# A change to a kernel

A Trainium2 kernel in raw Bass. Each change is traced through the code before it is run; then its result is given, and at the end why.

## The inputs

From the reference program:

~~~python
kernel_name = 'mk_macaron_d2_jaxref_r8_3e36d1'
~~~

The reference program's inputs, by name, type and shape:

~~~text
L0_attn_x: float32 [8, 256, 128]
L0_attn_Wqkv: float32 [384, 128]
L0_attn_Wout: float32 [128, 128]
L0_attn_bout: float32 [128]
L0_ffn_gate_w: float32 [128, 8]
L0_ffn_w1: float32 [8, 128, 512]
L0_ffn_w2: float32 [8, 512, 128]
L1_attn_W_q: float32 [128, 128]
L1_attn_b_q: float32 [128]
L1_attn_W_k: float32 [128, 128]
L1_attn_b_k: float32 [128]
L1_attn_W_v: float32 [128, 128]
L1_attn_b_v: float32 [128]
L1_attn_W_o: float32 [128, 128]
L1_attn_b_o: float32 [128]
L1_attn_rel_k_table: float32 [5, 8]
L1_attn_rel_v_table: float32 [5, 8]
L1_ffn_gate_W: float32 [8, 128]
L1_ffn_w1_e: float32 [8, 128, 512]
L1_ffn_w3_e: float32 [8, 128, 512]
L1_ffn_w2_e: float32 [8, 512, 128]
L1_ffn_w1_s: float32 [8, 128, 64]
L1_ffn_w3_s: float32 [8, 128, 64]
L1_ffn_w2_s: float32 [8, 64, 128]
~~~

## The kernel

This version passes the check below. Parts that the changes do not touch are left out, as marked.

~~~python
from contextlib import ExitStack
import numpy as np
import concourse.bass as bass
from concourse import mybir
FP32 = mybir.dt.float32
BF16 = mybir.dt.bfloat16
FP32R = mybir.dt.float32r
I32 = mybir.dt.int32
U32 = mybir.dt.uint32
ALU = mybir.AluOpType
ACT = mybir.ActivationFunctionType
AX = mybir.AxisListType
P = 128
B, S, D = 8, 256, 128
TPB = S // P
T = B * TPB
# ... lines 17 to 22 left out
TOP = 2
# ... lines 24 to 31 left out
CAP = 2 * S // E
H, HD = 16, 8
# ... lines 34 to 36 left out
class Net:
    def __init__(self, nc, ctx):
# ... lines 39 to 60 left out
        self.best = self.sb("best8", [B * E, 8])
# ... lines 62 to 71 left out
        views, at = {}, 0
# ... lines 73 to 90 left out
class Landed:
    def __init__(self, net, name, many):
        self.sem, self.base = net.shared(name)
        net.counts[name] = self.base + 16 * many
    def at(self, n):
        return self.base + 16 * n
class Chain:
    def __init__(self, eng, sem, base=0):
        self.eng, self.sem, self.base, self.n = eng, sem, base, 0
    def __call__(self, ins):
        ins.then_inc(self.sem, 1)
        self.n += 1
        return self.base + self.n
    def then_wait(self, ins):
        self.eng.wait_ge(self.sem, self(ins))
class Tally:
    def __init__(self, net, name, per, turns=B):
        self.sem, self.base = net.shared(name)
        self.new = self.base == 0
        self.per = per
        net.counts[name] = self.base + turns * per
    def prime(self, eng):
        if self.new:
            eng.sem_inc(self.sem, 1)
    def at(self, n, k):
        return n * self.per + (self.base + k + 1)
class Spread:
    def __init__(self, net, name):
        self.net = net
# ... lines 120 to 123 left out
    def vector(self, dve, g):
        net, v = self.net, self.net.nc.vector
# ... lines 126 to 136 left out
        at = slice(g * GROUP, (g + 1) * GROUP)
        v.tensor_scalar_add(net.vareps[:, at], net.mv[:, at, 1], EPS).then_inc(self.var_ready, 1)
    def gpsimd(self, pool):
        net = self.net
        for g in range(T // GROUP):
            pool.wait_ge(self.var_ready, g + 1)
            at = slice(g * GROUP, (g + 1) * GROUP)
# ... lines 144 to 147 left out
class Front:
    def __init__(self, net, name, gate_w, loaded, normed, split=False):
        self.net, self.gate_w, self.loaded, self.normed, self.split = net, gate_w, loaded, normed, split
# ... lines 151 to 157 left out
        self.exps = Tally(net, "front_exps", 1, 1)
        if split:
            self.lower = Tally(net, "front_lower", T // GROUP, 1)
    def vector(self, dve, chain, between=lambda g: None):
        net, v = self.net, self.net.nc.vector
        def lower(g):
            at = slice(g * GROUP * P, (g + 1) * GROUP * P)
# ... lines 165 to 185 left out
        dve.wait_ge(self.exps.sem, self.exps.at(0, 1))
# ... lines 187 to 190 left out
    def scalar(self, act, between=lambda g: None):
        net, nc = self.net, self.net.nc
        width = GROUP * P
        for g in range(T // GROUP):
            between(g)
            act.wait_ge(self.xnT_psum.sem, self.xnT_psum.at(0, g + 1))
            at = slice(g * width, (g + 1) * width)
# ... lines 198 to 202 left out
        nc.scalar.activation(net.prob[:, :, :], net.logit[:, :, :], ACT.Exp).then_inc(self.exps.sem, 1)
    def tensor(self, pe):
        net, nc = self.net, self.net.nc
# ... lines 206 to 221 left out
def normalise(net, dst, t):
    at = slice(t, t + 1) if isinstance(t, int) else bass.ds(t, 1)
    return net.nc.vector.tensor_scalar(dst, net.x[:, at, :].rearrange("p a d -> p (a d)"), net.mv[:, at, 0],
                                       net.rstd[:, at], ALU.subtract, ALU.mult)
class ExpertChoice:
    def __init__(self, net, name, gate_w, w1, w2, loaded):
        self.net, self.w1, self.w2 = net, w1, w2
        self.before = net.ready
# ... lines 230 to 238 left out
        pairs = B // 2
# ... lines 240 to 253 left out
        net.ready = (self.added.sem, self.added.at(pairs, 0))
    def turns(self, eng, prepare, experts):
        prepare(0)
        with eng.Fori(0, B // 2 - 1) as i:
            experts(i, True)
        experts(B // 2 - 1, False)
    def vector(self, dve):
        net, v = self.net, self.net.nc.vector
# ... lines 262 to 265 left out
        for t in (self.front.xn, self.front.logit, self.router_steps, self.picked, self.routed, self.prepared,
                  self.split_steps, self.selector,
                  self.spread, self.summed, self.added):
            t.prime(dve)
        chain = Chain(dve, self.router_steps.sem, self.router_steps.at(0, 0))
        self.front.vector(dve, chain)
        by_half = net.gate[:, :, :].rearrange("p t e -> p (t e)").rearrange("p (a n e) -> p n a e", a=TPB, n=B)
        chain.then_wait(v.tensor_copy(by_half, net.prob[:, :, :].rearrange("p (n a) e -> p n a e", a=TPB)))
        dve.wait_ge(self.probT_psum.sem, self.probT_psum.at(0, 1))
        chain.then_wait(v.tensor_copy(net.probT[:, :], net.bank[7][0:B * E, 256:512]))
# ... lines 276 to 287 left out
        for k, dst in enumerate((net.gate, net.pos)):
            src = net.bank[7][:, k * T * E:(k + 1) * T * E].rearrange("p (a n e) -> p n a e", a=TPB, n=B)
# ... lines 290 to 293 left out
        def prepare_tile(i, q):
            t = i * 4 + q
            at = slice(t, t + 1) if isinstance(t, int) else bass.ds(t, 1)
# ... lines 297 to 308 left out
        def select(i):
            dve.wait_ge(self.bcast.sem, self.bcast.at(i, 0))
            at = slice(i, i + 1) if isinstance(i, int) else bass.ds(i, 1)
# ... lines 312 to 323 left out
        def add(i, e):
# ... lines 325 to 327 left out
            for q in range(4):
                t = i * 4 + q
                at = slice(t, t + 1) if isinstance(t, int) else bass.ds(t, 1)
# ... lines 331 to 337 left out
        def experts(i, more):
# ... lines 339 to 350 left out
            at = slice(i * 4, i * 4 + 4) if isinstance(i, int) else bass.ds(i * 4, 4)
# ... lines 352 to 356 left out
    def scalar(self, act):
        net, nc = self.net, self.net.nc
        for t in (self.front.xnT, self.front.exps, self.xgT, self.hidden, self.ycopied):
            t.prime(act)
# ... lines 361 to 384 left out
    def tensor(self, pe):
        net, nc, mm = self.net, self.net.nc, self.net.nc.tensor.matmul
        if not self.before:
            pe.wait_ge(net.const, 4)
        for t in (self.front.xnT_psum, self.front.logits, self.probT_psum, self.turned, self.gathered, self.bcast,
                  self.up, self.down, self.combined):
            t.prime(pe)
# ... lines 392 to 394 left out
        for tt in range(TPB):
            ins = nc.tensor.transpose(net.bank[7][0:B * E, 256 + tt * P:256 + (tt + 1) * P],
                                      pr[:, tt * B * E:(tt + 1) * B * E], net.ident[:, :])
        ins.then_inc(self.probT_psum.sem, 1)
        pe.wait_ge(self.picked.sem, self.picked.at(0, 1))
        for k, src in enumerate((net.gateT, net.posT)):
            for tt in range(TPB):
                ins = nc.tensor.transpose(net.bank[7][:, (k * TPB + tt) * B * E:(k * TPB + tt + 1) * B * E],
                                          src[:, tt * P:(tt + 1) * P], net.ident[0:B * E, 0:B * E])
# ... lines 404 to 436 left out
        def combine(i, e):
# ... lines 438 to 440 left out
            for tt in range(TPB):
                for b in range(2):
                    rows = slice(CAP * b, CAP * (b + 1))
# ... lines 444 to 458 left out
def choice_buffers(net):
    rows, pairs = B * E, B // 2
# ... lines 461 to 464 left out
    net.shared_upper = net.late_rounded[:, net.choice_at + CHOICE_WORDS - 2 * F:]
    net.rowsels = v["row_selectors"].rearrange("r (i m) -> r i m", i=pairs)
    net.rowsel, net.posTb, net.posT = v["row_selector"], v["pick_number_T_bf16"], v["pick_number_T"]
    net.probT, net.leftT, net.gateT = v["prob_T"], v["left_T"], v["gate_T"]
    net.pos = v["pick_number"].rearrange("p (t e) -> p t e", e=E)
    net.y = v["pick_results"].rearrange("p (a d) -> p a d", a=2)
    net.xnq = net.prod2[:, :, :, :].rearrange("p a b d -> p (a b) d")
    net.pick = net.xnT_upper.rearrange("p (q e k) -> p q e k", q=4, e=E)
    parts = net.xnT_lower[:, 0:2 * 4 * D].rearrange("p (i q d) -> p i q d", i=2, q=4)
    net.xnq_upper, net.xnq_lower = parts[:, 0], parts[:, 1]
    third = net.choice_at // 3
    net.back = net.late[:, third:2 * third].rearrange("p (a k) -> p a k", a=4)
    net.xgT = net.late[:, 2 * third:3 * third].rearrange("p (e b k) -> p e b k", e=E, b=2)
    net.numbers = net.sb("numbers_row", [P, CAP])
    net.number_col = net.sb("numbers_column", [P, 1])
    net.choice_steps = net.sem("choice_constants_steps")
    net.choice_const = net.sem("choice_constants_ready")
def choice_constants(net, pool):
    g = net.nc.gpsimd
    g.iota(net.numbers[:, :], [[1, CAP]], base=1, channel_multiplier=0, allow_small_or_imprecise_dtypes=True)
    g.memset(net.rowsels[:, :, :], 1.0).then_inc(net.choice_steps, 1)
    g.iota(net.number_col[:, :], [[0, 1]], base=1, channel_multiplier=1,
# ... lines 487 to 492 left out
    for i in range(B // 2):
        part = view[:, i * E:(i + 1) * E, :, :]
        ins = g.affine_select(out=part, in_=part, compare_op=ALU.is_equal, fill=0.0, base=-2 * E * i,
                              pattern=[[-1, E], [-E, 2], [0, CAP]], channel_multiplier=1)
# ... lines 497 to 500 left out
    at = BLOCKS * ROW
    net.rows = v["block_rows"][:, 0:T * TOP * ROW].rearrange("p (t k w) -> p t k w", t=T, k=TOP)
    net.back_rows = v["block_rows"][:, 0:T * TOP * D].rearrange("p (t k d) -> p t k d", t=T, k=TOP)
    net.block_rows = v["block_rows"].rearrange("p (b w) -> p b w", b=BLOCKS)
    net.block_T = net.late_rounded[:, at:at + 4 * P].rearrange("p (i s k) -> p i s k", i=2, s=2)
    net.results = net.xnT[:, 0:SLOTS * D].rearrange("p (s d) -> p s d", s=SLOTS)
    net.hidden = net.hid[:, 0].rearrange("p (s f) k -> p s (f k)", s=2)
    net.hiddenT = net.hid[:, 1].rearrange("p (s f) k -> p s f k", s=2)
    net.place = net.sb("row_places", [P, T, TOP], U32)
    net.chosen = net.sb("chosen_bf16", [P, T, E], BF16)
    net.blocks = net.sb("blocks_by_expert", [P, E])
    net.block_end = net.sb("block_ends", [P, E])
    net.expert_of = net.sb("expert_of_block", [1, BLOCKS], I32)
    net.before_it = net.sb("tokens_before", [P, P], BF16)
    net.every = net.sb("tokens_all", [P, P], BF16)
    net.resume = net.sb("scan_resume", [P, E, T])
    net.block_sizes = net.sb("block_sizes", [P, T])
    net.block_numbers = net.sb("block_numbers", [1, BLOCKS])
    net.empty_row = net.sb("empty_row", [P, ROW])
    net.token_steps = net.sem("token_constants_steps")
    net.token_const = net.sem("token_constants_ready")
def token_constants(net, pool):
# ... lines 523 to 527 left out
    g.iota(net.block_sizes[:, :], [[P, T]], base=0, channel_multiplier=0, allow_small_or_imprecise_dtypes=True)
    g.iota(net.block_numbers[:, :], [[1, BLOCKS]], base=0, channel_multiplier=0,
           allow_small_or_imprecise_dtypes=True).then_inc(net.token_steps, 1)
    pool.wait_ge(net.token_steps, 1)
    g.affine_select(out=net.before_it[:, :], in_=net.before_it[:, :], compare_op=ALU.is_ge, fill=0.0, base=-1,
                    pattern=[[1, P]], channel_multiplier=-1)
    g.memset(net.resume[:, :, 0], 0.0)
    g.memset(net.empty_row[:, D:D + 1].bitcast(I32), NOWHERE).then_inc(net.token_const, 1)
class TokenChoice:
    def __init__(self, net, name, gate_w, whole, lower, upper, loaded):
        self.net, self.loaded = net, loaded
        (self.w1, self.w3, self.w2), self.lower = whole, lower
        self.uppers = upper
        self.before = net.ready
# ... lines 542 to 550 left out
        self.units = [("shared", t) for t in range(T)] + [("routed", b) for b in range(BLOCKS)]
        n = len(self.units)
# ... lines 553 to 575 left out
        net.ready = (self.added.sem, self.added.at(1, 0))
# ... lines 577 to 595 left out
    def sync(self, sp):
        net = self.net
        sp.wait_ge(self.sent.sem, self.sent.at(T * TOP))
        blocks = self.sorted_rows.rearrange("(b p) w -> p b w", p=P)
        for n in range(FETCHES):
            at = slice(n * FETCH, (n + 1) * FETCH)
            sp.dma_start(net.block_rows[:, at, :], blocks[:, at, :]).then_inc(self.fetched[n].sem, 16)
        for slot, landed in enumerate(self.returned):
            sp.wait_ge(landed.sem, landed.at(len(range(slot, BLOCKS, SLOTS))))
        results = self.result_rows.rearrange("(t p k) d -> p t (k d)", p=P, k=TOP)
        for g, landed in enumerate(self.back):
            at = slice(g * GROUP, (g + 1) * GROUP)
            sp.dma_start(net.back_rows[:, at, :, :].rearrange("p t k d -> p t (k d)"), results[:, at, :]
                         ).then_inc(landed.sem, 16)
    def vector(self, dve):
        net, v = self.net, self.net.nc.vector
# ... lines 612 to 615 left out
        for t in (self.front.xn, self.front.lower, self.front.logit, self.router_steps, self.selected, self.placed,
                  self.experts, self.gated, self.out, self.rows_lower, self.added):
            t.prime(dve)
# ... lines 619 to 636 left out
        def out(i):
            kind, n = self.units[i]
# ... lines 639 to 651 left out
        for i in range(len(self.units) + 1):
            if i + 1 < len(self.units):
# ... lines 654 to 660 left out
        for g in range(groups):
            at = slice(g * GROUP, (g + 1) * GROUP)
# ... lines 663 to 668 left out
    def add_back(self, dve, g, steps):
        net, at = self.net, slice(g * GROUP, (g + 1) * GROUP)
# ... lines 671 to 674 left out
    def token_choice(self, dve, chain):
        net, v = self.net, self.net.nc.vector
# ... lines 677 to 720 left out
        after = net.v[0:1, :, :, :].rearrange("p a b d -> p (a b d)")[:, 0:BLOCKS * E].rearrange("p (n e) -> p n e", e=E)
        chain.then_wait(v.tensor_tensor(after, net.block_numbers[:, :].unsqueeze(2).to_broadcast([1, BLOCKS, E]),
                                        net.block_end[0:1, :].unsqueeze(1).to_broadcast([1, BLOCKS, E]), ALU.is_ge))
# ... lines 724 to 727 left out
    def gpsimd(self, pool):
        net, g = self.net, self.net.nc.gpsimd
        self.numbered.prime(pool)
        self.front.spread.gpsimd(pool)
        g.iota(net.rows[:, :, :, D:D + 1].bitcast(I32).rearrange("p t k w -> p t (k w)"), [[TOP * P, T], [1, TOP]],
               base=0, channel_multiplier=TOP).then_inc(self.numbered.sem, 1)
        for n in range(T // GROUP):
            at = slice(n * GROUP, (n + 1) * GROUP)
# ... lines 736 to 754 left out
    def scalar(self, act):
        net, nc = self.net, self.net.nc
        for t in (self.front.xnT, self.front.exps, self.act, self.hidT, self.rows_upper):
            t.prime(act)
        if self.splits:
            self.weights_upper.prime(act)
# ... lines 761 to 783 left out
        for i in range(len(self.units) + 1):
            if i >= 1:
                hidden_T(i - 1)
            if i + 1 < len(self.units):
# ... lines 788 to 791 left out
    def tensor(self, pe):
        net, nc, mm = self.net, self.net.nc, self.net.nc.tensor.matmul
        if not self.before:
            pe.wait_ge(net.const, 4)
        for t in (self.front.xnT_psum, self.front.logits, self.counted, self.up, self.turned, self.down, self.rowsT):
            t.prime(pe)
# ... lines 798 to 809 left out
        def halves(w, i):
            kind, n = self.units[i]
# ... lines 812 to 816 left out
        def up(i):
            kind, n = self.units[i]
            pe.wait_ge(self.gated.sem, self.gated.at(0, max(i - 1, 0)))
            if kind == "shared":
                high, low = (part[:, n * P:(n + 1) * P] for part in (net.xnT_upper, net.xnT_lower))
# ... lines 822 to 847 left out
        def down(i):
            kind, n = self.units[i]
# ... lines 850 to 861 left out
        for i in range(len(self.units) + 1):
            if i + 1 < len(self.units):
                up(i + 1)
            ahead = i + 2 - self.first_block
            if 0 <= ahead < BLOCKS:
                read_expert(ahead)
                turn_rows(ahead)
            if i >= 1:
                down(i - 1)
            if i < len(self.units):
                turn_hidden(i)
VS = 32
ST = 64
MASKED = slice(51, 58)
SPLIT_Q = ((0, 3), (3, 2), (5, 1))
SPLIT_K = ((0, 0, 2, 3), (0, 5, 1, 1), (1, 1, 2, 3), (2, 2, 1, 1))
SCALE = float(HD) ** -0.5
class Attention:
    def __init__(self, net, name, rel, w):
        self.net, self.name, self.rel, self.w = net, name, rel, w
        self.before = net.ready
        self.pairs = ((0, 0), (1, 0), (1, 1)) if rel else ((0, 0), (1, 1))
        self.units = [(qt, kt, u) for qt, kt in self.pairs for u in range(2)]
        nu = len(self.units)
        self.units_first = sum(1 for qt, _, _ in self.units if qt == 0)
        self.spread = Spread(net, name)
        self.xn = Tally(net, "attn_xn", 1)
        self.xnT_psum = Tally(net, "attn_xnT_psum", 1)
        self.xnT = Tally(net, "attn_xnT", 1)
        self.proj = Tally(net, "attn_proj", 2)
        self.proj_read = Tally(net, "attn_proj_read", 2)
        self.parts = Tally(net, "attn_parts", 1)
        self.stacks = Tally(net, "attn_stacks", 1)
        self.stackT = Tally(net, "attn_stackT", 4)
        self.stackTm = Tally(net, "attn_stackTm", 2)
        self.qkT = Tally(net, "attn_qkT", 4)
        self.a_scored = Tally(net, "attn_a_scored", nu)
        self.amax = Tally(net, "attn_amax", nu)
        self.mparts = Tally(net, "attn_mparts", 1)
# ... lines 901 to 906 stand in the diff
        self.attended = Tally(net, "attn_attended", 2)
        self.oT_psum = Tally(net, "attn_oT_psum", 1)
        self.oT = Tally(net, "attn_oT", 1)
        self.y = Tally(net, "attn_y", 1)
        self.added = Tally(net, "attn_added", 1)
        self.biased = Tally(net, "attn_biased", 1)
        self.front_steps = Tally(net, "attn_front_steps", 13 if rel else 6)
        self.max_steps = Tally(net, "attn_max_steps", 8 if rel else 6)
        self.back_steps = Tally(net, "attn_back_steps", 9 if rel else 5)
        self.vready = Tally(net, "attn_vready", 1)
        self.pvT = Tally(net, "attn_pvT", 2)
        self.pv_tokens = Tally(net, "attn_pv_tokens", 2)
        net.ready = (self.added.sem, self.added.at(B, 0))
    def permute(self, copy, dst, src, back=False):
        if self.rel:
            return copy(dst[:, 0:S], src[:, 0:S])
        for tt in range(TPB):
            runs = ((slice(tt * P, tt * P + 120), slice(tt * 120, tt * 120 + 120)),
                    (slice(tt * P + 120, tt * P + 128), slice(240 + tt, 255 + tt, 2)))
            for patched, natural in runs:
                to, fro = (natural, patched) if back else (patched, natural)
                ins = copy(dst[:, to], src[:, fro])
        return ins
    def turns(self, eng, first, step):
        first()
        with eng.Fori(0, B // 2 - 1) as i:
            step(i * 2, 0, True, True)
            step(i * 2 + 1, 1, True, True)
        step(B - 2, 0, True, False)
        step(B - 1, 1, False, False)
    def vector(self, dve):
        net, v = self.net, self.net.nc.vector
        if self.before:
            dve.wait_ge(*self.before)
        for t in (self.xn, self.proj_read, self.parts, self.stacks, self.amax, self.mparts, self.special, self.attended,
                  self.added, self.vready, self.front_steps, self.max_steps, self.back_steps):
            t.prime(dve)
        self.spread.vector(dve, 0)
        if self.rel:
            v.memset(net.qs[:, :, :, :, MASKED].rearrange("p b t h s -> p (b t h) s"), 0.0)
        self.spread.wait(dve, 0)
        def normalise(n):
            dve.wait_ge(self.xnT_psum.sem, self.xnT_psum.at(n, 0))
            for tt in range(TPB):
                t = n * TPB + tt
                at = slice(t, t + 1) if isinstance(t, int) else bass.ds(t, 1)
# ... lines 953 to 955 left out
        def project(n, b, tt, chain):
            dve.wait_ge(self.proj.sem, self.proj.at(n, tt + 1))
            main, shifted = net.bank[4], net.bank[5]
            if self.rel:
# ... lines 960 to 967 left out
        def split(n, b, chain, between=lambda: None, then=lambda: None):
            dve.wait_ge(self.proj_read.sem, self.proj_read.at(n, 2))
            chain.then_wait(v.tensor_copy(net.part[:, 0], net.qk[:, :, :]))
            chain.then_wait(v.tensor_tensor(net.rest[:, :, :], net.qk[:, :, :], net.part[:, 0], ALU.subtract))
            between()
            chain.then_wait(v.tensor_copy(net.part[:, 1], net.rest[:, :, :]))
            chain.then_wait(v.tensor_tensor(net.rest[:, :, :], net.rest[:, :, :], net.part[:, 1], ALU.subtract))
            v.tensor_copy(net.part[:, 2], net.rest[:, :, :]).then_inc(self.parts.sem, 1)
# ... lines 976 to 978 left out
            for tt in range(TPB):
                slots = net.qs[:, b, tt, :, 0:48].rearrange("p h (s d) -> p h s d", d=HD)
                for i, (first, many) in enumerate(SPLIT_Q):
                    q = net.part[:, i, tt, 0:D].rearrange("p (h d) -> p h d", d=HD).unsqueeze(2)
                    v.tensor_copy(slots[:, :, first:first + many, :], q.to_broadcast([P, H, many, HD]))
                slots = net.ks[:, tt, :, 0:48].rearrange("p h (s d) -> p h s d", d=HD)
                for i, first, many, step in SPLIT_K:
                    k = net.part[:, i, tt, D:2 * D].rearrange("p (h d) -> p h d", d=HD).unsqueeze(2)
                    ins = v.tensor_copy(slots[:, :, first:first + (many - 1) * step + 1:step, :],
                                        k.to_broadcast([P, H, many, HD]))
            ins.then_inc(self.stacks.sem, 1)
        def special_scores(n, b, chain):
            if not self.rel:
# ... lines 992 to 1001 left out
        def special_values(n, b, chain):
            sp = net.sp[:, b]
            dve.wait_ge(self.pspecial.sem, self.pspecial.at(n, 1))
            if self.rel:
                for tt in range(TPB):
                    v2 = net.kv2[:, b, tt, :, D:2 * D].rearrange("p b (h d) -> p b h d", d=HD)
                    ins = v.tensor_tensor(net.prod2[:, tt, :, :].rearrange("p b (h d) -> p b h d", d=HD), v2,
                                          sp[:, tt, :, :].unsqueeze(3).to_broadcast([P, 2, H, HD]), ALU.mult)
# ... lines 1010 to 1015 left out
        def largest(n, a):
            qt, kt, u = self.units[a]
            dve.wait_ge(self.a_scored.sem, self.a_scored.at(n, a + 1))
            out = net.mx[:, int(kt != qt), qt, :].rearrange("p (j r) -> p r j", r=2)[:, :, 4 * u:4 * u + 4]
            v.reduce_max(out, net.scores[:, 0].rearrange("p r (j k) -> p r j k", j=4), AX.X).then_inc(self.amax.sem, 1)
        def maximum(n, b, chain):
            dve.wait_ge(self.amax.sem, self.amax.at(n, len(self.units)))
            m = net.mx[:, 0, :, :]
            sp = net.sp[:, b]
            if self.rel:
# ... lines 1026 to 1037 left out
            if self.rel:
                ins = v.tensor_tensor(sp, sp, net.mneg[:, :, :].unsqueeze(2).to_broadcast([P, TPB, 2, H]), ALU.add)
# ... lines 1040 to 1042 left out
        def finish(n, qt, chain):
            dve.wait_ge(self.pv_tokens.sem, self.pv_tokens.at(n, qt + 1))
            pv = net.bank[6 + qt].rearrange("p (h s) -> p h s", s=VS)
            den = net.den[:, qt, :]
            chain.then_wait(v.tensor_tensor(den, pv[:, :, HD], net.spsum[:, qt, :], ALU.add))
            chain.then_wait(v.reciprocal(den, den))
            o = net.att[:, qt, :].rearrange("p (h d) -> p h d", d=HD)
            src = pv[:, :, 0:HD]
            if self.rel:
                chain.then_wait(v.tensor_tensor(o, src, net.prod2[:, qt, 0, :].rearrange("p (h d) -> p h d", d=HD),
                                                ALU.add))
                src = o
            v.tensor_tensor(o, src, den.unsqueeze(2).to_broadcast([P, H, HD]),
                            ALU.mult).then_inc(self.attended.sem, 1)
        def add(n):
            dve.wait_ge(self.y.sem, self.y.at(n, 1))
            dve.wait_ge(self.biased.sem, self.biased.at(n, 1))
            at = slice(n * TPB, (n + 1) * TPB) if isinstance(n, int) else bass.ds(n * TPB, TPB)
# ... lines 1061 to 1089 left out
        def project_and_maximise(n, b, with_max=True, with_front=True, then=lambda: None):
            most = len(self.units)
            if with_front:
                front = chain_of(self.front_steps, n + 1)
            maxima = iter(range(most))
            def some(many):
                for _ in range(many if with_max else 0):
                    largest(n, next(maxima))
            some(1)
            if with_front:
                project(n + 1, 1 - b, 0, front)
            some(1)
            if with_front:
                project(n + 1, 1 - b, 1, front)
                split(n + 1, 1 - b, front, lambda: some(1), lambda: some(int(most > 4)))
                some(1)
                special_scores(n + 1, 1 - b, front)
                assert front.n == self.front_steps.per, front.n
            for a in maxima if with_max else ():
                largest(n, a)
            then()
            if with_max:
                longest = chain_of(self.max_steps, n)
                maximum(n, b, longest)
                assert longest.n == self.max_steps.per, longest.n
        def step(n, b, with_max, with_front):
            back = chain_of(self.back_steps, n)
            if with_front:
                normalise(n + 2)
            special_values(n, b, back)
            project_and_maximise(n + 1, 1 - b, with_max, with_front, lambda: finish(n, 0, back))
            if with_max:
                values(n + 1, 1 - b)
            finish(n, 1, back)
            assert back.n == self.back_steps.per, back.n
            add(n)
        self.turns(dve, first, step)
# ... lines 1127 to 1139 stand in the diff
            t.prime(act)
        def normed(n):
            act.wait_ge(self.xnT_psum.sem, self.xnT_psum.at(n, 1))
            self.permute(nc.scalar.copy, net.xnTb[:, 1:1 + S], net.bank[4][:, 0:S]).then_inc(self.xnT.sem, 1)
        def stacked(n, b, groups):
            for g in groups:
                dst = (net.qT[:, 0], net.kT[:, b, 0], net.qT[:, 1], net.kT[:, b, 1])[g]
                act.wait_ge(self.stackT.sem, self.stackT.at(n, g + 1))
                nc.scalar.copy(dst.rearrange("p j t -> p (j t)"), net.bankb[4 + g % 2]).then_inc(self.qkT.sem, 1)
        def shifted_queries(n):
            for tt in range(TPB):
                act.wait_ge(self.stackTm.sem, self.stackTm.at(n, tt + 1))
                nc.scalar.copy(net.qTm[:, tt].rearrange("p j t -> p (j t)"), net.bankb[6 + tt]
                               ).then_inc(self.qTb.sem, 1)
        def special(n, b):
            act.wait_ge(self.special.sem, self.special.at(n, 1))
            sp = net.sp[:, b] if self.rel else net.sp[:, b, :, 0, :]
            nc.scalar.activation(sp, sp, ACT.Exp).then_inc(self.pspecial.sem, 1)
        def exponentials(n):
            for i in range(len(self.units)):
                act.wait_ge(self.b_scored.sem, self.b_scored.at(n, i + 1))
                act.wait_ge(self.pv.sem, self.pv.at(n, max(i - 1, 0)))
                nc.scalar.activation(net.pT[:, i % 2, :, :], net.scores[:, 1], ACT.Exp).then_inc(self.exps.sem, 1)
                if i == self.units_first:
                    by_head(n, 0)
            by_head(n, 1)
        def by_head(n, qt):
            act.wait_ge(self.pv.sem, self.pv.at(n, (self.units_first, len(self.units))[qt]))
            nc.scalar.copy(net.pvT[:, qt, :], net.bank[6 + qt]).then_inc(self.pvT.sem, 1)
        def turned(n):
            act.wait_ge(self.oT_psum.sem, self.oT_psum.at(n, 1))
            self.permute(nc.scalar.copy, net.oT[:, :], net.bank[0][:, 0:S], back=True).then_inc(self.oT.sem, 1)
        def first():
            for n in range(2):
                normed(n)
                stacked(n, n, range(4))
# ... lines 1176 to 1185 left out
    def tensor(self, pe):
        net, nc, mm = self.net, self.net.nc, self.net.nc.tensor.matmul
        w = self.w
        nu = len(self.units)
        pe.wait_ge(net.att_const, 1)
        pe.wait_ge(*w["loaded"])
        for t in (self.xnT_psum, self.proj, self.stackT, self.stackTm, self.a_scored, self.b_scored, self.pv,
                  self.pv_tokens, self.oT_psum, self.y):
            t.prime(pe)
        def score(slot, left, right, u, mask):
# ... lines 1196 to 1201 left out
            for jj in range(4):
                for r in range(2):
                    rows = slice(64 * r, 64 * r + 64)
# ... lines 1205 to 1214 left out
        def project(n, tt):
# ... lines 1216 to 1219 left out
            if self.rel:
                ins = mm(net.bank[5][:, 0:2 * D], net.xnTb[:, tt * P:(tt + 1) * P], w["qkv"][:, D:3 * D],
                         start=True, stop=True)
            ins.then_inc(self.proj.sem, 1)
        def turn_stack(src, bank):
            for j in range(H // 2):
                ins = nc.tensor.transpose(bank[:, j * P:(j + 1) * P],
                                          src[:, 2 * j:2 * j + 2, :].rearrange("p h s -> p (h s)"), net.identb[:, :])
            return ins
        def stacks(n, b, groups):
            for g in groups:
                if g == 0:
                    pe.wait_ge(self.stacks.sem, self.stacks.at(n, 1))
                    pe.wait_ge(self.proj_read.sem, self.proj_read.at(n, 2))
                if g >= 2:
                    pe.wait_ge(self.qkT.sem, self.qkT.at(n, g - 1))
                src = (net.qs[:, b, 0], net.ks[:, 0], net.qs[:, b, 1], net.ks[:, 1])[g]
                turn_stack(src, net.bankb[4 + g % 2]).then_inc(self.stackT.sem, 1)
        def query_scores(n, b, a):
            qt, kt, u = self.units[a]
            if a == 0:
                pe.wait_ge(self.qkT.sem, self.qkT.at(n, 4))
                if not (isinstance(n, int) and n == 0):
                    pe.wait_ge(self.added.sem, self.added.at(n - 1, 0))
            pe.wait_ge(self.amax.sem, self.amax.at(n, a))
            score(0, net.qT[:, qt], net.kT[:, b, kt], u, w["mask"][kt == qt]).then_inc(self.a_scored.sem, 1)
        def key_scores(n, b, i):
            qt, kt, u = self.units[i]
            if i == 0:
                pe.wait_ge(self.qTb.sem, self.qTb.at(n, 2))
            pe.wait_ge(self.exps.sem, self.exps.at(n, i))
            score(1, net.kT[:, b, kt], net.qTm[:, qt], u, w["maskT"][kt == qt]).then_inc(self.b_scored.sem, 1)
        def shifted_queries(n, b):
            pe.wait_ge(self.mparts.sem, self.mparts.at(n, 1))
            pe.wait_ge(self.attended.sem, self.attended.at(n, 0))
            for tt in range(TPB):
                turn_stack(net.qs[:, b, tt], net.bankb[6 + tt]).then_inc(self.stackTm.sem, 1)
        def values(n, b, i):
            qt, kt, u = self.units[i]
# ... lines 1259 to 1264 stand in the diff
                    h = 2 * (4 * u + jj) + r
                    rows, cols = slice(32 * (h % 4), 32 * (h % 4) + VS), slice(h // 4 * P, (h // 4 + 1) * P)
                    ins = mm(net.bank[6 + qt][rows, cols], net.vaug[:, kt, h, :],
                             net.pT[:, i % 2, r, jj * P:(jj + 1) * P], start=(first and jj < 2),
                             stop=(kt == qt and u == 1 and jj >= 2), skip_group_check=True)
            ins.then_inc(self.pv.sem, 1)
        def by_token(n, qt):
            pe.wait_ge(self.pvT.sem, self.pvT.at(n, qt + 1))
            for c in range(H // 4):
                ins = nc.tensor.transpose(net.bank[6 + qt][:, c * P:(c + 1) * P], net.pvT[:, qt, c * P:(c + 1) * P],
                                          net.ident[:, :])
            ins.then_inc(self.pv_tokens.sem, 1)
        def turn_attended(n):
            pe.wait_ge(self.attended.sem, self.attended.at(n, 2))
            for tt in range(TPB):
                ins = nc.tensor.transpose(net.bank[0][:, tt * P:(tt + 1) * P], net.att[:, tt, :], net.ident[:, :])
            ins.then_inc(self.oT_psum.sem, 1)
        def output(n):
            pe.wait_ge(self.oT.sem, self.oT.at(n, 1))
            for tt in range(TPB):
                y = net.bank[1][:, tt * D:(tt + 1) * D]
                ins = mm(y, net.oT[:, tt * P:(tt + 1) * P], w["out"], start=True, stop=True)
            ins.then_inc(self.y.sem, 1)
        def first():
            turn_normed(0)
            project(0, 0)
            project(0, 1)
            stacks(0, 0, range(4))
            turn_normed(1)
            for a in range(nu):
                query_scores(0, 0, a)
                if a < TPB:
                    project(1, a)
            stacks(1, 1, range(4))
            shifted_queries(0, 0)
        def step(n, b, with_max, with_front):
# ... lines 1301 to 1329 left out
def attention_buffers(net):
    sb = net.sb
    net.xnTb = sb("normed_T_batch", [P, 1 + S])
# ... lines 1333 to 1335 left out
    net.qk = v["q_k"].rearrange("p (t c) -> p t c", t=TPB)
    net.part = v["bf16_parts"].rearrange("p (i t c) -> p i t c", i=3, t=TPB)
    net.rest = v["split_rest"].rearrange("p (t c) -> p t c", t=TPB)
    net.prod = v["special_products"].rearrange("p (t a d) -> p t a d", t=TPB, a=2)
    net.xnT_lower = lower[:, 0:T * P]
    net.vaug = sb("v_and_one", [P, TPB, H, VS])
    net.pvT = net.hid[:, 1].rearrange("p a b -> p (a b)").rearrange("p (a b) -> p a b", a=2)
    net.v = sb("v_tokens", [P, 2, TPB, D])
    net.prod2 = sb("special_values", [P, TPB, 2, D])
    net.spsum = sb("special_sum", [P, TPB, H])
    net.kv2, upper = net.sb_twice("kv_self_and_previous", [P, 2, TPB, 2, 2 * D])
    net.xnT_upper = upper[:, :, :, :, :].rearrange("p a b c d -> p (a b c d)")
    net.sp = sb("special_scores", [P, 2, TPB, 2, H])
    net.mx = sb("score_max", [P, 2, TPB, H])
    net.mneg = sb("minus_max", [P, TPB, H])
    net.mrest = sb("minus_max_rest", [P, TPB, H])
    net.qs = sb("q_stack", [P, 2, TPB, H, ST], BF16)
    net.ks = sb("k_stack", [P, TPB, H, ST], BF16)
    net.qT = net.hid[:, 0].rearrange("p a b -> p (a b)").bitcast(BF16).rearrange("p (t u k) -> p t u k", t=TPB, k=P)
    stacks = TPB * (H // 2) * P // 2
    net.late, net.late_rounded = net.sb_twice("stacks_and_choice", [P, 3 * stacks + CHOICE_WORDS])
    net.qTm = net.late[:, 0:stacks].bitcast(BF16).rearrange("p (t u k) -> p t u k", t=TPB, k=P)
    net.kT = net.late[:, stacks:3 * stacks].bitcast(BF16).rearrange("p (b t u k) -> p b t u k", b=2, t=TPB, k=P)
    net.choice_at = 3 * stacks
    net.pT = net.xnT[:, :].rearrange("p (a b k) -> p a b k", a=2, b=2)
    net.den = sb("softmax_sum", [P, TPB, H])
    net.att = sb("attended_tokens", [P, TPB, D])
    net.oT = sb("attended_T", [P, S])
    net.add_far = sb("add_far", [P, 3 * D])
    net.add_self = sb("add_self", [P, 2 * D])
    net.add_prev = sb("add_prev", [P, 2 * D])
    net.first_row = sb("first_row_mask", [P, 1])
    net.short_row = sb("short_patch_rows", [P, 1])
    net.causal = sb("causal_masks", [P, 4, P], BF16)
    net.member = sb("patch_members", [7, P])
    net.bias = sb("biases_everywhere", [P, 3 * D])
    net.table = sb("rel_tables_everywhere", [P, 2, 3, HD])
    net.patchsum = net.sem("patch_members_multiplied")
    net.made = net.sem("attention_constants_steps")
    net.att_const = net.sem("attention_constants_ready")
    net.biases = net.sem("biases_loaded")
def attention_constants(net, block_gpsimd):
    g, pool = net.nc.gpsimd, block_gpsimd
    chain = Chain(pool, net.made)
    for t, value in ((net.xnTb[:, 0:1], 0.0), (net.vaug[:, :, :, :], 0.0),
                     (net.qs[:, :, :, :, :].rearrange("p b t h s -> p (b t h s)"), 0.0),
                     (net.ks[:, :, :, :], 0.0), (net.first_row[:, :], 0.0),
                     (net.short_row[:, :], 0.0), (net.causal[:, :, :], 0.0), (net.member[:, :], 1.0)):
# ... lines 1384 to 1387 left out
    for i, (base, sign) in enumerate(((S // 2 - 2, 1), (-2, 1), (S // 2 - 2, -1), (-2, -1))):
        g.affine_select(out=net.causal[:, i, :], in_=net.causal[:, i, :], compare_op=ALU.is_ge, fill=NEG,
                        base=base, pattern=[[-sign, P]], channel_multiplier=sign)
    g.affine_select(out=net.first_row[:, :], in_=net.first_row[:, :], compare_op=ALU.is_ge, fill=NEG, base=-1,
                    pattern=[[0, 1]], channel_multiplier=1)
    g.affine_select(out=net.short_row[:, :], in_=net.short_row[:, :], compare_op=ALU.is_ge, fill=NEG, base=-120,
                    pattern=[[0, 1]], channel_multiplier=1)
    whole = net.member[:, 0:120].rearrange("p (b i r) -> p b i r", b=3, r=2)
    g.affine_select(out=whole, in_=whole, compare_op=ALU.is_equal, fill=0.0, base=0,
                    pattern=[[-2, 3], [0, 20], [-1, 2]], channel_multiplier=1)
    chain.then_wait(g.affine_select(out=net.member[:, 120:128], in_=net.member[:, 120:128], compare_op=ALU.is_equal,
                                    fill=0.0, base=-6, pattern=[[0, 8]], channel_multiplier=1))
    pool.wait_ge(net.biases, 9 * 16)
    far = net.add_far
    chain.then_wait(g.tensor_scalar(far[:, 0:D], net.bias[:, 0:D], SCALE, None, ALU.mult))
    for kv in range(2):
        b = net.bias[:, (1 + kv) * D:(2 + kv) * D].rearrange("p (h d) -> p h d", d=HD)
        for row, dst in ((0, far[:, (1 + kv) * D:(2 + kv) * D]), (1, net.add_prev[:, kv * D:(kv + 1) * D]),
                         (2, net.add_self[:, kv * D:(kv + 1) * D])):
            ins = g.tensor_tensor(dst.rearrange("p (h d) -> p h d", d=HD), b,
                                  net.table[:, kv, row, :].unsqueeze(1).to_broadcast([P, H, HD]), ALU.add)
# ... lines 1409 to 1411 left out
def attention_mask(net, dve):
# ... lines 1413 to 1415 left out
    patches = net.bank[0][:, 0:7]
    for tt in range(TPB):
        v.tensor_copy(net.ks[:, tt, :, MASKED], patches.unsqueeze(1).to_broadcast([P, H, 7]))
        for b in range(2):
            ins = v.tensor_scalar(net.qs[:, b, tt, :, MASKED], patches.unsqueeze(1).to_broadcast([P, H, 7]), -1.0,
                                  -NEG, ALU.add, ALU.mult)
    ins.then_inc(net.att_const, 1)
def attention_mask_members(net, pe):
    pe.wait_ge(net.made, 2)
    net.nc.tensor.transpose(net.bank[0][:, 0:7], net.member[:, :], net.ident[0:7, 0:7]).then_inc(net.patchsum, 1)
def build(nc, x, l0_qkv, l0_out, l0_bout, l1_q, l1_k, l1_v, l1_bq, l1_bk, l1_bv, l1_out, l1_bout, rel_k, rel_v,
          l0_gate, l0_w1, l0_w2, l1_gate, l1_w1, l1_w3, l1_w2, l1_s1, l1_s3, l1_s2, out, stages=range(6)):
    with ExitStack() as ctx:
        net = Net(nc, ctx)
        l0_gate_sb = net.sb("l0_gate_w", [P, E])
        l0_w1_sb, w1_upper = net.sb_twice("l0_w1", [P, E, F])
        l0_w2_sb, w3_upper = net.sb_twice("l0_w2", [P, E, FT, D])
        l1_gate_sb = net.sb("l1_gate_w", [P, E])
        l1_w1_sb, w1_lower = net.sb_twice("l1_w1", [P, NE, F])
        l1_w3_sb, w3_lower = net.sb_twice("l1_w3", [P, NE, F])
        l1_w2_sb = net.sb("l1_w2", [P, NE, FT, D])
        l0_loaded = net.sem("l0_weights_loaded")
        l1_loaded = net.sem("l1_weights_loaded")
        net.gates_loaded = (net.sem("router_weights_loaded"), 2 * 16)
        stored = net.sem("stored")
        net.wqkv0 = net.sb("l0_wqkv", [P, 3 * D])
        net.wqkv1 = net.sb("l1_wqkv", [P, 3 * D])
        l0_wout = net.sb("l0_wout", [P, D])
        l1_wout = net.sb("l1_wout", [P, D])
        l0_bias = net.sb("l0_bout", [P, D])
        l1_bias = net.sb("l1_bout", [P, D])
        att_loaded = net.sem("attention_weights_loaded")
        attention_buffers(net)
        choice_buffers(net)
        token_buffers(net)
        l1_upper = ((w1_upper, w3_upper[:, :, :, :].rearrange("p e f d -> p e (f d)")), net.shared_upper)
        patched = dict(qkv=net.wqkv0[:, :], out=l0_wout[:, :], bias=l0_bias[:, :], loaded=(att_loaded, 4 * 16),
# ... lines 1453 to 1459 stand in the diff
        def l1_ffn(name):
            made.append(TokenChoice(net, name, l1_gate_sb[:, :], (l1_w1_sb, l1_w3_sb, l1_w2_sb),
                                    (w1_lower, w3_lower), l1_upper, (l1_loaded, 6 * 16)))
        for stage in stages:
            if stage in (0, 2):
                l0_ffn(f"l0_ffn_{stage}")
            if stage in (1, 4):
                made.append(Attention(net, f"attn_{stage}", stage == 4, causal if stage == 4 else patched))
            if stage in (3, 5):
                l1_ffn(f"l1_ffn_{stage}")
        first_attention = next((stage for stage in made if isinstance(stage, Attention)), None)
        block = ctx.enter_context(nc.Block())
        @block.sync
        def _(sp):
            for g, loaded in enumerate(net.xload):
                at = slice(g * GROUP, (g + 1) * GROUP)
                sp.dma_start(net.x[:, at, :], x.rearrange("b (a p) d -> p (b a) d", p=P)[:, at, :]).then_inc(loaded, 16)
            second = lambda w: w.rearrange("e (f p) d -> p (e f) d", p=P).rearrange("p (e f) d -> p e f d", e=E)
            sp.dma_start(l0_gate_sb[:, :], l0_gate).then_inc(net.gates_loaded[0], 16)
            sp.dma_start(l1_gate_sb[:, :], l1_gate).then_inc(net.gates_loaded[0], 16)
            sp.dma_start(l0_w1_sb[:, :, :], l0_w1.rearrange("e d f -> d e f")).then_inc(l0_loaded, 16)
            sp.dma_start(l0_w2_sb[:, :, :, :], second(l0_w2)).then_inc(l0_loaded, 16)
            row = lambda b: b.rearrange("(a n) -> a n", a=1)
            sp.dma_start(net.wqkv0[:, :], l0_qkv).then_inc(net.biases, 16)
            for i, w in enumerate((l1_q, l1_k, l1_v)):
                sp.dma_start(net.wqkv1[:, i * D:(i + 1) * D], w).then_inc(net.biases, 16)
            for i, b in enumerate((l1_bq, l1_bk, l1_bv)):
                sp.dma_start(net.bias[:, i * D:(i + 1) * D], row(b).to_broadcast([P, D])).then_inc(net.biases, 16)
            for i, t in enumerate((rel_k, rel_v)):
                sp.dma_start(net.table[:, i, :, :].rearrange("p r d -> p (r d)"),
                             row(t.rearrange("r d -> (r d)")[0:3 * HD]).to_broadcast([P, 3 * HD])
                             ).then_inc(net.biases, 16)
            sp.dma_start(l0_wout[:, :], l0_out).then_inc(att_loaded, 16)
            sp.dma_start(l1_wout[:, :], l1_out).then_inc(att_loaded, 16)
            sp.dma_start(l0_bias[:, :], row(l0_bout).to_broadcast([P, D])).then_inc(att_loaded, 16)
            sp.dma_start(l1_bias[:, :], row(l1_bout).to_broadcast([P, D])).then_inc(att_loaded, 16)
# ... lines 1496 to 1510 left out
        def _(pool):
# ... lines 1512 to 1514 left out
            nc.gpsimd.affine_select(out=net.ident[:, :], in_=net.ident[:, :], compare_op=ALU.is_equal, fill=0.0,
                                    base=0, pattern=[[-1, P]], channel_multiplier=1).then_inc(net.const, 1)
# ... lines 1517 to 1546 left out
def kernel(**inputs):
# ... lines 1548 to 1556 left out
    out = nc.dram_tensor("out_x", (B, S, D), FP32, kind="ExternalOutput").ap()
# ... lines 1558 to 1560 left out
~~~

## The check

Each version is built for the chip and then run in the instruction-level simulator with its race detector on. The run must end, and the outputs must be finite and agree with the reference within bounds. A version can fail by a data race, a semaphore race, a deadlock, NaN or inf, wrong values, a read of memory that it has not written, or a refusal by the build. The simulator fills memory that was never written with NaN and refuses most reads of bytes that still belong to an earlier tile.

## Change 1, to the kernel above

~~~diff
--- before.py
+++ after.py
@@ -901,6 +901,8 @@
         self.qTb = Tally(net, "attn_qTb", 2)
         self.b_scored = Tally(net, "attn_b_scored", nu)
         self.exps = Tally(net, "attn_exps", nu)
+        self.diagonal = [i for i, (qt, kt, u) in enumerate(self.units) if rel and qt == kt]
+        self.cleared = Tally(net, "attn_cleared", max(len(self.diagonal), 1))
         self.pv = Tally(net, "attn_pv", nu)
         self.special = Tally(net, "attn_special", 1)
         self.pspecial = Tally(net, "attn_pspecial", 1)
@@ -1127,13 +1129,24 @@
     def gpsimd(self, pool):
         net, g = self.net, self.net.nc.gpsimd
         self.biased.prime(pool)
+        if self.diagonal:
+            self.cleared.prime(pool)
         self.spread.gpsimd(pool)
         pool.wait_ge(*self.w["loaded"])
-        for n in range(B):
+        def bias(n):
             xt = net.x[:, n * TPB:(n + 1) * TPB, :]
             pool.wait_ge(self.xn.sem, self.xn.at(n, 1))
             g.tensor_tensor(xt, xt, self.w["bias"].unsqueeze(1).to_broadcast([P, TPB, D]),
                             ALU.add).then_inc(self.biased.sem, 1)
+        bias(0)
+        for n in range(B):
+            if n + 1 < B:
+                bias(n + 1)
+            for i in self.diagonal:
+                pool.wait_ge(self.exps.sem, self.exps.at(n, i + 1))
+                part = net.pT[:, i % 2].rearrange("p r (j k) -> p (r j) k", k=P)
+                g.affine_select(out=part, in_=part, compare_op=ALU.is_ge, fill=0.0, base=-2,
+                                pattern=[[0, H // 2], [1, P]], channel_multiplier=-1).then_inc(self.cleared.sem, 1)
     def scalar(self, act):
         net, nc = self.net, self.net.nc
         for t in (self.xnT, self.qkT, self.qTb, self.exps, self.pspecial, self.pvT, self.oT):
@@ -1259,6 +1272,8 @@
             if i == 0:
                 pe.wait_ge(self.vready.sem, self.vready.at(n, 1))
             pe.wait_ge(self.exps.sem, self.exps.at(n, i + 1))
+            if i in self.diagonal:
+                pe.wait_ge(self.cleared.sem, self.cleared.at(n, self.diagonal.index(i) + 1))
             first = i == 0 or self.units[i - 1][0] != qt
             for jj in range(4):
                 for r in range(2):
@@ -1453,7 +1468,7 @@
                        mask=(None, None), maskT=(None, None))
         causal = dict(qkv=net.wqkv1[:, :], out=l1_wout[:, :], bias=l1_bias[:, :], loaded=(att_loaded, 4 * 16),
                       mask=((slice(P - 1, P), net.causal[:, 0, P - 1:P]), (slice(0, P), net.causal[:, 1, :])),
-                      maskT=((slice(0, 1), net.causal[:, 2, 0:1]), (slice(0, P), net.causal[:, 3, :])))
+                      maskT=((slice(0, 1), net.causal[:, 2, 0:1]), None))
         made = []
         def l0_ffn(name):
             made.append(ExpertChoice(net, name, l0_gate_sb[:, :], l0_w1_sb, l0_w2_sb, (l0_loaded, 2 * 16)))
~~~

### Trace

1. The diff by hunk.
 - `Attention.__init__`: adds the list `self.diagonal` and the Tally `cleared` on shared name "attn_cleared", per = `max(len(self.diagonal), 1)`.
 - `gpsimd`: primes `cleared` only if `self.diagonal`; the bias add becomes `bias(n)`, issued one batch ahead; an in-place `affine_select` on `net.pT[:, i % 2]` is added per diagonal unit, after an `exps` wait, and increments `cleared`.
 - `tensor`, `values`: an added PE wait on `cleared` for diagonal units.
 - `build`: the causal `maskT` diagonal entry becomes `None`.

2. The unit lists. For stage 1, `rel` is False, pairs are ((0,0),(1,1)), nu = 4, and `if rel and qt == kt` gives `diagonal = []`. For stage 4, pairs are (0,0),(1,0),(1,1), nu = 6, and `diagonal = [0, 1, 4, 5]`. So `cleared.per` is 1 in stage 1 and 4 in stage 4.

3. Mask geometry. `causal[:, 3]` was built with base -2, sign -1, so pattern [[1, P]] and channel_multiplier -1: NEG where k - p - 2 < 0. The new select keeps where -2 - p + k >= 0. On the transposed scores p is the key and k the query, so both drop the same entries. Do the other dims fit? `net.xnT` viewed "p (a b k)" with T*P = 2048 gives k = 512 = 4*128; "p r (j k) -> p (r j) k" gives [128, 8, 128], and the pattern is [[0, 8], [1, 128]]. The shapes agree.

4. Operand legality: `pT` is a view of `net.xnT`, which the PE reads as a moving operand and `exponentials` writes, so it lies in SBUF. Pool may read and write SBUF. Each Q7 core touches its own 16 partitions, in place, so no cross-core dependence arises here.

5. Could unmasked exponentials overflow before being cleared? The score carries the negative row maximum, which in the rel case also takes in special scores; a masked entry could exceed it, but exp needs a gap near 88 to reach inf. With normalised inputs and SCALE = 8^-0.5 that is unlikely. The weights' magnitudes are not printed; this is a small risk.

6. `maskT=(..., None)`: does `score` accept None? The body is partly left out, but `patched` passes `mask=(None, None), maskT=(None, None)` through the same `score`, so None is a handled value. The off-diagonal entry, index False, is unchanged.

7. Slot reuse in `pT`. ACT writes slot i%2 for unit i after `pv.at(n, max(i - 1, 0))`, meaning values of unit i-2 are finished. Those values themselves wait for `cleared` of unit i-2 if diagonal. So Pool's write of i-2 precedes ACT's rewrite through cleared, then PE, then pv. The ordering is closed inside a batch. Across batches, exponential 0 of batch n+1 waits `pv.at(n+1, 0)`, equal to all six of batch n.

8. Bias moved ahead. `bias(n + 1)` waits `xn.at(n + 1, 1)`, incremented after the DVE has normalised that batch. DVE `add(n)` waits `biased.at(n, 1)`; Pool has issued bias(n) by the previous trip. Trip n=0: bias(0), bias(1), both normalised in DVE `first` (ACT's `first` already takes `normed` for n = 0, 1). Trip 1: bias(2) needs `normalise(n + 2)` of step 0, which is issued first in the step. Last trip: no bias(8). Batches are disjoint slices of `net.x`. No cycle from this part.

9. Counts of `cleared`. The Tally rule: `self.sem, self.base = net.shared(name)`; `self.new = self.base == 0`; `net.counts[name] = self.base + turns * per`. `prime` adds 1 only if `new`. `at(n, k)` = n*per + base + k + 1. The invariant is that after an instance the semaphore stands at counts + 1.
 Check with `attn_xn`, per 1: stage 1 primes 1 and increments 8 times, giving 9; stage 4 has base 8, `at(0, 0)` = 9. The scheme is consistent when every promised increment happens.

10. The same for "attn_cleared". Stage 1 is built first (`for stage in stages`, range(6)): base 0, new True, counts set to 0 + 8*1 = 8. Its `gpsimd` skips the prime, since `diagonal` is empty, and `for i in self.diagonal` makes no trip. Real increments: 0; real prime: 0.
 Stage 4: same name, base 8, `new` False. `self.cleared.prime(pool)` is called but does nothing. The semaphore is 0 when stage 4 starts.

11. Is `shared` possibly giving 0 again for the second instance? Its body is left out. But `prime` with `new = base == 0` together with `net.counts[name] = ...` only makes sense if base is the stored count; `Landed` stores counts in the same way. Does any other printed line raise `cleared`? Only the `affine_select(...).then_inc(self.cleared.sem, 1)`. Nothing makes up the missing 9.

12. Run of stage 4, batch 0. ACT does exp 0 and, once key scores 1 are in, exp 1 (its wait is `pv.at(0, 0)`, already met). Pool: cleared goes 0 -> 1, then 1 -> 2. PE in `values(0, b, 0)`: `i in self.diagonal` is true, index 0, so it waits `cleared.at(0, 1)` = 0*4 + 8 + 1 + 1 = 10. The value is at most 2. ACT at i = 2 waits `b_scored.at(0, 3)`, which needs key scores 2, and PE issues those only after values 0. Pool at i = 4 waits `exps.at(0, 5)`, which needs ACT. PE, ACT and Pool are held for ever; DVE's `finish` waits on `pv_tokens` behind PE.

13. Does stage 1 fail sooner? Its PE never enters the `cleared` wait, as `diagonal` is empty, and its Pool issues no select. Stages 1 to 3 run as before. One more shared semaphore is used; the total cannot be formed from the printed lines.

14. Weighing: the stall in stage 4 is certain on every schedule, given step 11's reading of `shared`: nine units of count are promised by stage 1 and never made. Overflow and semaphore shortage are remote. The forecast is a hang at the first `values` of the causal attention.

Verdict before the run: it deadlocks (chance of passing: 4 in 100).

### Result

The version deadlocked.

~~~text
DeadlockException: Deadlock detected!
simulate(): machine quiescent with 51 timeline(s) still parked — deadlock:
  core 0 I-11601: parked on SemWait { wait: SyncWait { sync_type: semaphore, id: 165, ant_name: Some("attn_cleared"), wait_mode: sem_ge_reg, wait_value: None, wait_reg: Some("PE_tmp_11598") }, receive_overhead_ns: 29 }
  core 0 I-118: parked on SemWait { wait: SyncWait { sync_type: semaphore, id: 207, ant_name: Some("rows_sent"), wait_mode: sem_ge_imm, wait_value: Some(1024), wait_reg: None }, receive_overhead_ns: 0 }
  core 0 I-3898: parked on SemWait { wait: SyncWait { sync_type: semaphore, id: 159, ant_name: Some("attn_a_scored"), wait_mode: sem_ge_reg, wait_value: None, wait_reg: Some("DVE_tmp_3895") }, receive_overhead_ns: 7 }
[cut]
~~~

## Trying a fix

Steps 10 and 12 found it: I-11601, holding register PE_tmp_11598, is the PE parked on "attn_cleared"; the message prints no target value. The repair must stop stage 1 reserving counts that it never makes, so the Tally is built only where diagonal units exist.

~~~diff
--- before.py
+++ after.py
@@ -903,5 +903,6 @@
         self.exps = Tally(net, "attn_exps", nu)
         self.diagonal = [i for i, (qt, kt, u) in enumerate(self.units) if rel and qt == kt]
-        self.cleared = Tally(net, "attn_cleared", max(len(self.diagonal), 1))
+        if self.diagonal:
+            self.cleared = Tally(net, "attn_cleared", len(self.diagonal))
         self.pv = Tally(net, "attn_pv", nu)
         self.special = Tally(net, "attn_special", 1)
~~~

Stage 4 now makes the first "attn_cleared" Tally, with base 0, so Pool's prime counts and the first select brings the semaphore to 2, the value of `cleared.at(0, 1)`. Every use of `cleared` is guarded by a non-empty `diagonal`, so stage 1 never touches it. What remains is what the hang hid: the select's access pattern, the left-out body of `score` with None, and exponentials of unmasked scores. Each looks sound, so a pass is likely. Chance of passing: 86 in 100.

The patched version passed the check.

The patched version passed, which confirms the count repair in the simulator; it was not run on a chip. The patch cures the fault, adds no wait, gives up nothing of the change, and no other printed place needs mending. The base of 0 and "Each looks sound" rested partly on the left-out bodies of `shared` and `score`.

## Why change 1 failed

The rule comes from the code: a `Tally` registers `turns * per` increments for the instance that follows, so each of them must be issued, and so must the prime of the first instance. Before the change no count "attn_cleared" existed, and the mask entry in `maskT` did the clearing in the scores. The Trainium skill's page on debugging hangs names unsatisfiable semaphore waits as a cause of hangs, so a chip would hang too (not run).

The trace in hindsight. The forecast before the first run was right. Step 10 decided it, with step 12's value of 10 against at most 2; both recount correctly. One detail of step 12 is false: "DVE's `finish` waits on `pv_tokens` behind PE". In `step`, `largest` for the next batch runs before `finish`, and the message shows DVE parked on `attn_a_scored`. Step 11 rested on the left-out body of `shared`; the hang and the pass of the patched version support its reading. The patched version keeps the in-place select, the `None` mask and the early bias, so the doubt in step 5 and the readings in steps 6 and 8 are settled for these inputs in the simulator, but not for a chip.

To carry over. When a named semaphore's running base is shared by several instances, check for each instance that the increments it registers are really issued wherever a wait counts on them, and that the first instance issues the prime, above all where a new counter is used by only one variant and a `max(..., 1)` covers the empty case.
